# A change to a kernel

A Trainium2 kernel in raw Bass. Each change is traced through the code before it is run; then its result is given, and at the end why.

## The inputs

From the reference program:

~~~python
kernel_name = 'mk_adj_resnorm_d4_adj_r2_22e05a'
~~~

The reference program's inputs, by name, type and shape:

~~~text
x: float32 [4096, 128]
adj: float32 [4096, 4096]
L0_gnn_W_self: float32 [128, 128]
L0_gnn_W_neigh: float32 [128, 128]
L1_gnn_kernel: float32 [128, 128]
L1_gnn_bias: float32 [128]
L2_gnn_W1: float32 [128, 128]
L2_gnn_b1: float32 [128]
L2_gnn_W2: float32 [128, 128]
L2_gnn_b2: float32 [128]
L3_gnn_W: float32 [128, 128]
L3_gnn_b: float32 [128]
~~~

## The kernel

This version passes the check below.

~~~python
import concourse.bass as bass
from concourse import mybir
from contextlib import ExitStack
def kernel_body(
    nc: bass.Bass,
    adj_tiles: bass.AP,
    x_blocks: bass.AP,
    x_t: bass.AP,
    W_self: bass.AP,
    W_neigh: bass.AP,
    L1_kernel: bass.AP,
    L1_bias: bass.AP,
    W1: bass.AP,
    b1: bass.AP,
    W2: bass.AP,
    b2: bass.AP,
    L3_W: bass.AP,
    L3_b: bass.AP,
    out: bass.AP,
):
    fp32 = mybir.dt.float32
    fp32r = mybir.dt.float32r
    ALU = mybir.AluOpType
    ACT = mybir.ActivationFunctionType
    P = 128
    D = x_t.shape[0]
    N = x_t.shape[1]
    CHUNKS, TILES = adj_tiles.shape[0], adj_tiles.shape[1]
    CW = N // CHUNKS
    BPC = CW // P
    BPT = 2
    TW = BPT * CW
    PASSES = 6
    LAST = PASSES - 1
    RAW = 6
    SPLIT = 9
    BANKS = 8
    EPS = 1e-5
    NORM = [0, 1, 3, 5]
    ONE, BOTH, FIRST, SECOND, WHOLE = range(5)
    FIRST_ORDER = (
        [(0, i, q, WHOLE) for q in range(7) for i in (0, 1)]
        + [(0, 0, 7, WHOLE)] + [(0, 2, q, WHOLE) for q in range(5)] + [(0, 1, 7, WHOLE)]
        + [(0, 2, 5, WHOLE), (0, 3, 3, WHOLE), (0, 2, 6, WHOLE), (0, 3, 4, WHOLE), (0, 3, 5, WHOLE), (0, 2, 7, WHOLE)]
        + [(0, 3, 0, BOTH), (0, 3, 6, WHOLE), (0, 3, 1, BOTH), (0, 4, 4, WHOLE), (0, 4, 0, BOTH), (0, 3, 7, WHOLE),
           (0, 3, 2, BOTH), (0, 4, 5, WHOLE), (0, 4, 1, BOTH), (0, 4, 6, WHOLE), (0, 4, 2, BOTH), (0, 5, 5, WHOLE),
           (0, 5, 0, BOTH), (0, 4, 7, WHOLE), (0, 4, 3, BOTH)]
        + [(0, 5, 1, BOTH), (0, 5, 6, WHOLE), (0, 5, 2, BOTH), (0, 5, 3, BOTH),
           (0, 5, 7, WHOLE), (0, 5, 4, BOTH)]
        + [(0, 6, 6, WHOLE), (0, 6, 0, BOTH), (0, 6, 1, BOTH), (0, 6, 2, BOTH), (0, 6, 7, WHOLE), (0, 6, 3, BOTH),
           (0, 6, 4, BOTH), (0, 6, 5, BOTH)]
        + [(0, 7, q, BOTH) for q in range(5)]
        + [(0, 7, q, FIRST) for q in range(5, 7)] + [(0, 7, 7, WHOLE)] + [(0, 7, q, SECOND) for q in range(5, 7)]
        + [(1, 2, 2, ONE), (1, 3, 3, ONE), (1, 4, 4, ONE)]
    )
    NEXT_ORDER = (
        [(0, 1, 1, ONE), (0, 2, 1, ONE), (0, 0, 0, ONE), (0, 5, 5, ONE), (0, 1, 0, ONE), (0, 5, 6, ONE),
         (0, 2, 0, ONE), (0, 5, 7, ONE), (0, 4, 4, ONE)]
        + [(0, 3, 0, BOTH), (0, 4, 0, BOTH), (0, 3, 1, BOTH), (0, 4, 1, BOTH), (0, 3, 2, BOTH), (0, 6, 6, ONE),
           (0, 4, 2, BOTH), (0, 5, 0, BOTH), (0, 5, 1, BOTH), (0, 4, 3, BOTH), (0, 6, 7, ONE), (0, 5, 2, BOTH),
           (0, 5, 3, BOTH), (0, 6, 0, BOTH), (0, 6, 1, BOTH), (0, 5, 4, BOTH), (0, 6, 2, BOTH), (0, 6, 3, BOTH),
           (0, 7, 7, ONE), (0, 6, 4, BOTH), (0, 6, 5, BOTH)]
    )
    TAIL_ORDER = (
        [(0, 7, 0, BOTH), (0, 7, 1, BOTH), (1, 2, 2, ONE), (0, 7, 2, BOTH), (1, 3, 3, ONE)]
        + [(0, 7, q, FIRST) for q in range(3, 7)] + [(0, 7, q, SECOND) for q in range(3, 7)]
    )
    LAST_TAIL_ORDER = (
        [(1, 7, 7, ONE), (0, 7, 0, BOTH), (1, 3, 3, ONE), (1, 7, 6, ONE), (0, 7, 1, BOTH), (1, 2, 2, ONE),
         (1, 4, 3, ONE), (0, 7, 2, BOTH), (1, 7, 5, ONE), (1, 3, 2, ONE), (1, 4, 4, ONE), (1, 4, 2, ONE)]
        + [(0, 7, q, FIRST) for q in range(3, 7)] + [(0, 7, q, SECOND) for q in range(3, 7)]
    )
    LAST_ORDER = (
        [(0, 1, 1, ONE), (0, 2, 1, ONE), (0, 3, 1, WHOLE), (0, 5, 5, ONE), (0, 0, 0, ONE), (0, 5, 6, ONE),
         (0, 5, 7, ONE), (0, 1, 0, ONE), (0, 4, 1, WHOLE), (0, 5, 2, ONE), (0, 2, 0, ONE), (0, 5, 1, WHOLE),
         (0, 5, 3, ONE), (0, 3, 0, ONE), (0, 5, 4, ONE), (0, 4, 0, ONE), (0, 6, 6, ONE), (0, 6, 1, WHOLE),
         (0, 6, 7, ONE), (0, 5, 0, ONE), (0, 6, 3, ONE), (0, 6, 2, WHOLE), (0, 6, 4, ONE), (0, 7, 0, ONE),
         (0, 6, 5, ONE), (0, 6, 0, ONE), (0, 7, 2, WHOLE), (0, 7, 3, ONE), (0, 7, 1, WHOLE), (0, 7, 4, ONE)]
    )
    KEPT = [CHUNKS - 1 - q for q in (1, 2)]
    ORDERS = [FIRST_ORDER] + 3 * [NEXT_ORDER + TAIL_ORDER] + [NEXT_ORDER + LAST_TAIL_ORDER, LAST_ORDER]
    def chunk(p, i):
        return i if p % 2 == 0 else CHUNKS - 1 - i
    STEPS = []
    PRODUCTS = []
    for s in range(PASSES):
        for ahead, i, q, kind in ORDERS[s]:
            p = s + ahead
            if kind == SECOND:
                g = STEPS.index((p, chunk(p, i), chunk(p, q), 0, False))
                PRODUCTS += [(g, 1), (g + 1, 1)]
                continue
            if (p, chunk(p, i), chunk(p, q)) in [step[:3] for step in STEPS]:
                continue
            g = len(STEPS)
            whole = kind == WHOLE
            STEPS += [(p, chunk(p, i), chunk(p, q), h, whole) for h in range(2)]
            PRODUCTS += [(g, 0), (g + 1, 0)]
            if kind == BOTH:
                PRODUCTS += [(g, 1), (g + 1, 1)]
    TOTAL = len(STEPS)
    SPLIT_NO = {g: s for s, g in enumerate(g for g in range(TOTAL) if not STEPS[g][4])}
    SPLIT_STEP = list(SPLIT_NO)
    DEG_NO = {g: d for d, g in enumerate(g for g in range(TOTAL) if STEPS[g][0] == 0)}
    DEG_FIRST = {STEPS[g][1]: g for g in reversed(DEG_NO)}
    DEG_LAST = {STEPS[g][1]: g for g in DEG_NO}
    EARLY_NO = {g: e for e, g in enumerate(g for g, ahead in PRODUCTS if ahead)}
    LAST_USE = {g: at for at, (g, ahead) in enumerate(PRODUCTS)}
    RESIDUAL_FROM = max(DEG_NO) + 1
    SUM_OF = [(STEPS[g][0] + ahead, STEPS[g][1]) for g, ahead in PRODUCTS]
    BEGUN = {}
    ENDED = {}
    for at, key in enumerate(SUM_OF):
        BEGUN.setdefault(key, at)
        ENDED[key] = at
    FINISH = sorted(ENDED, key=ENDED.get)
    FINISH_NO = {key: m for m, key in enumerate(FINISH)}
    F_COUNT = [sum(1 - ahead for g, ahead in PRODUCTS[:ENDED[key] + 1]) for key in FINISH]
    FIRST_ENDED = [ENDED[key] for key in FINISH if key[0] == 0]
    PARTS = 8
    ROWS_AT = [
        11, 17, 38, 50, 63, 83, 108, 127
    ]
    DEGREES_AT = [
        30, 40, 52, 73, 97, 116, 144, 173
    ]
    WEIGHT_AT = [
        31, 43, 55, 75, 99, 119, 147, 175, 192, 196, 199, 219, 237, 259, 277, 303, 317, 321, 325, 347, 365, 387,
        405, 431, 445, 449, 453, 475, 493, 515, 533, 559, 573, 578, 582, 603, 621, 643, 661, 701, 720, 725, 731,
        738, 741, 749, 762, 768
    ]
    X_HI_AT = [
        422, 423, 424, 425, 427, 428, 429, 430
    ]
    SELF_AT = [
        426, 432, 436, 501, 598, 756, 822, 966
    ]
    SUM_AT = [
        431, 435, 470, 574, 710, 798, 950, 1062, 1174, 1206, 1238, 1342, 1422, 1518, 1598, 1694, 1790, 1822,
        1854, 1966, 2046, 2142, 2222, 2318, 2422, 2454, 2486, 2590, 2670, 2766, 2846, 2942, 3038, 3070, 3102,
        3214, 3294, 3390, 3470, 3678, 3774, 3814, 3877, 3918, 3956, 4021, 4102, 4145
    ]
    SILU_AT = 32 * [None] + [
        3054, 3094, 3126, 3222, 3302, 3398, 3478, 3686, 3813, 3838, 3886, 3958, 3982, 4038, 4142, 4146
    ]
    SCALE_AT = [
        433, 437, 502, 606, 757, 830, 973, 1102, None, None, None, None, None, None, None, None, None, None,
        None, None, None, None, None, None, None, None, None, None, None, None, None, None, None, None, None,
        None, None, None, None, None, 3837, 3878, 3957, 4022, 4054, 4101, 4144, 4147
    ]
    OP_HI_AT = [
        434, 438, 510, 630, 758, 854, 974, 1110, 1230, 1246, 1286, 1374, 1454, 1550, 1630, 1742, 1806, 1838,
        1870, 1974, 2054, 2150, 2230, 2326, 2478, 2501, 2502, 2622, 2702, 2798, 2878, 2990, 3062, 3101, 3134,
        3230, 3310, 3406, 3486, 3694
    ]
    X_LO_AT = [
        6, 38, 70, 102, 134, 166, 198, 230
    ]
    RDEG_AT = [
        262, 358, 446, 566, 686, 790, 918, 1046
    ]
    BIAS_AT = [
        278, 382, 470, 582, 702, 806, 926, 1062, 1182, 1197, 1238, 1342, 1422, 1518, 1598, 1694, 1790, 1822,
        1854, 1966, 2046, 2142, 2222, 2318, 2430, 2445, 2453, 2590, 2670, 2766, 2846, 2942, 3038, 3078, 3110,
        3214, 3294, 3390, 3470, 3678, 3782, 3821, 3878, 3956, 3957, 4022, 4134, 4145
    ]
    RESIDUAL_AT = 40 * [None] + [
        3814, 3838, 3886, 3958, 4021, 4054, 4142, 4146
    ]
    NORM_AT = [
        294, 398, 486, 590, 718, 814, 934, 1078, 1196, 1214, 1262, 1358, 1438, 1534, 1614, 1710, None, None,
        None, None, None, None, None, None, 2444, 2454, 2470, 2606, 2686, 2782, 2862, 2958, None, None, None,
        None, None, None, None, None, 3822, 3870, 3955, 4020, 4038, 4102, 4144, 4147
    ]
    OP_AT = [
        318, 422, 510, 614, 734, 830, 950, 1110, 1198, 1222, 1270, 1366, 1446, 1550, 1630, 1726, 1798, 1830,
        1862, 1974, 2054, 2150, 2230, 2326, 2446, 2462, 2494, 2614, 2694, 2798, 2878, 2974, 3062, 3102, 3134,
        3230, 3310, 3406, 3486, 3694
    ]
    END = max(u for u in SCALE_AT + NORM_AT if u) // PARTS + 1
    BANK = {}
    BEFORE = {}
    free = [(b, None) for b in range(BANKS)]
    held = []
    for at in range(WEIGHT_AT[-1] + 1):
        free += [(b, user) for until, b, user in held if until <= at]
        held = [h for h in held if h[0] > at]
        users = [("rows", m) for m in range(CHUNKS) if ROWS_AT[m] == at]
        users += [("z", m) for m in range(PASSES * CHUNKS) if (DEGREES_AT + WEIGHT_AT[CHUNKS:])[m] == at]
        users += [("sum", FINISH_NO[key]) for key in SUM_OF[at:at + 1] if BEGUN[key] == at]
        for user in users:
            BANK[user], BEFORE[user] = free.pop(0)
            kind, m = user
            until = {"rows": at + 4, "z": WEIGHT_AT[m] + 4, "sum": ENDED[FINISH[m]] + 3}[kind]
            held.append((until, BANK[user], user))
    ctx = ExitStack()
    with ctx:
        def sb(name, shape, dt=fp32):
            return ctx.enter_context(nc.sbuf_tensor(name, shape, dt))
        def pb(name, shape):
            return ctx.enter_context(nc.psum_tensor(name, shape, fp32))
        def sem(name):
            return ctx.enter_context(nc.semaphore(name))
        op_hi = sb("op_hi", [P, 2, N], fp32r)
        op_lo = sb("op_lo", [P, 2, N], fp32r)
        x_rows = sb("x_rows", [P, N])
        raw = sb("raw", [P, RAW, TW])
        adj_hi = sb("adj_hi", [P, SPLIT, TW], fp32r)
        adj_lo = sb("adj_lo", [P, SPLIT, TW], fp32r)
        deg_part = sb("deg_part", [P, 2, TW])
        deg_sum = sb("deg_sum", [P, CW])
        w_res = sb("w_res", [P, D])
        w_neigh = sb("w_neigh", [P, D])
        w_l1 = sb("w_l1", [P, D])
        w_1 = sb("w_1", [P, D])
        w_2 = sb("w_2", [P, D])
        w_3 = sb("w_3", [P, D])
        b_l1 = sb("b_l1", [P, D])
        b_1 = sb("b_1", [P, D])
        b_2 = sb("b_2", [P, D])
        b_3 = sb("b_3", [P, D])
        ident = sb("ident", [P, P])
        ones = sb("ones", [P, 1])
        minus_half = sb("minus_half", [P, BPC])
        xt = sb("xt", [P, CW])
        t_agg = sb("t_agg", [P, 2, CW])
        t_y = sb("t_y", [P, 2, CW])
        t_x = sb("t_x", [P, CW])
        t_aux = sb("t_aux", [P, CW])
        rdeg = sb("rdeg", [P, BPC])
        stats = sb("stats", [P, 2, BPC, 6])
        moments = sb("moments", [P, 2, BPC, 2])
        var_eps = sb("var_eps", [P, 2, BPC])
        rstd = sb("rstd", [P, 2, BPC])
        shift = sb("shift", [P, 2, BPC])
        acc = pb("acc", [P, BANKS, CW])
        WEIGHTS = [(w_res[:], W_self), (w_neigh[:], W_neigh), (w_l1[:], L1_kernel), (w_1[:], W1), (w_2[:], W2),
                   (w_3[:], L3_W), (b_l1[:], L1_bias.rearrange("d o -> (d o)").partition_broadcast(P)),
                   (b_1[:], b1.rearrange("d o -> (d o)").partition_broadcast(P)),
                   (b_2[:], b2.rearrange("d o -> (d o)").partition_broadcast(P)),
                   (b_3[:], L3_b.partition_broadcast(P))]
        W_OF = [w_neigh, w_l1, w_1, w_2, w_3, w_3]
        B_OF = [None, b_l1, b_1, b_2, b_3, b_3]
        x_loaded = [sem(f"x_loaded{k}") for k in range(CHUNKS)]
        raw_loaded = [sem(f"raw_loaded{s}") for s in range(RAW)]
        w_loaded = sem("w_loaded")
        xt_loaded = sem("xt_loaded")
        stored = sem("stored")
        ident_zeroed = sem("ident_zeroed")
        ident_ready = sem("ident_ready")
        ones_ready = sem("ones_ready")
        half_ready = sem("half_ready")
        w_res_ready = sem("w_res_ready")
        hi_ready = sem("hi_ready")
        lo_ready = sem("lo_ready")
        f_done = sem("f_done")
        e_done = sem("e_done")
        deg_step = sem("deg_step")
        deg_ready = sem("deg_ready")
        rows_done = sem("rows_done")
        rows_out = sem("rows_out")
        agg_out = sem("agg_out")
        deg_rows_done = sem("deg_rows_done")
        z_done = sem("z_done")
        deg_clip = sem("deg_clip")
        rdeg_ready = sem("rdeg_ready")
        res_ready = sem("res_ready")
        zb_ready = sem("zb_ready")
        silu_ready = sem("silu_ready")
        y_ready = sem("y_ready")
        stats_ready = sem("stats_ready")
        moments_ready = sem("moments_ready")
        var_ready = sem("var_ready")
        rstd_ready = sem("rstd_ready")
        shift_ready = sem("shift_ready")
        edge_norm_ready = sem("edge_norm_ready")
        norm_ready = sem("norm_ready")
        op_hi_ready = sem("op_hi_ready")
        op_ready = sem("op_ready")
        block = ctx.enter_context(nc.Block())
        def cols(t, c):
            return t[:, c * CW:(c + 1) * CW]
        def op_cols(t, p, c):
            return t[:, p % 2, c * CW:(c + 1) * CW]
        def op_block(t, p, j):
            return t[:, p % 2, j * P:(j + 1) * P]
        def rows4(t):
            return t.rearrange("p (b d) -> p b d", b=BPC)
        def kept(k):
            return deg_part[:, 0, KEPT.index(k) * CW:(KEPT.index(k) + 1) * CW]
        def hidden(c):
            return kept(c) if c in KEPT else t_x[:]
        def norm_no(m):
            return NORM.index(m // CHUNKS) * CHUNKS + m % CHUNKS
        def op_no(p, k):
            return k if p == 0 else CHUNKS + FINISH_NO[p - 1, k]
        def wait_raw(eng, g):
            eng.wait_ge(raw_loaded[g % RAW], 16 * (g // RAW + 1))
        def wait_split_used(eng, s):
            g = SPLIT_STEP[s]
            if g in EARLY_NO:
                eng.wait_ge(e_done, EARLY_NO[g] + 1)
            else:
                eng.wait_ge(f_done, g + 1)
        @block.sync
        def _(sp):
            def load_x(k):
                sp.dma_start(cols(x_rows, k), cols(x_blocks, k)).then_inc(x_loaded[k], 16)
            for g, (p, r, k, h, whole) in enumerate(STEPS):
                if g % 4 == 0 and g // 4 < CHUNKS:
                    load_x(g // 4)
                if g >= RAW:
                    before = g - RAW
                    if STEPS[before][4]:
                        sp.wait_ge(f_done, before + 1)
                    else:
                        sp.wait_ge(lo_ready, SPLIT_NO[before] + 1)
                    if before in DEG_NO:
                        sp.wait_ge(deg_step, DEG_NO[before] + 1)
                sp.dma_start(raw[:, g % RAW, :], adj_tiles[r, 2 * k + h]).then_inc(raw_loaded[g % RAW], 16)
        @block.tensor
        def _(pe):
            def take(user):
                if BEFORE[user] is not None:
                    kind, m = BEFORE[user]
                    if kind == "rows":
                        pe.wait_ge(rows_out, m + 1)
                    elif kind == "sum":
                        pe.wait_ge(agg_out, m + 1)
                    elif m < CHUNKS:
                        pe.wait_ge(y_ready, BPC * (m + 1))
                    else:
                        pe.wait_ge(zb_ready, m - CHUNKS + 1)
                return acc[:, BANK[user], :]
            def begin(at):
                key = SUM_OF[at]
                user = ("sum", FINISH_NO[key])
                first = BEGUN[key] == at
                return take(user) if first else acc[:, BANK[user], :], first, ENDED[key] == at
            def whole_step(at, g, k, h):
                bank, first, ends = begin(at)
                if SUM_OF[at][0] == 0:
                    pe.wait_ge(x_loaded[k], 16)
                    rows = cols(x_rows, k)
                else:
                    pe.wait_ge(op_ready, op_no(LAST, k) + 1)
                    rows = kept(k)
                wait_raw(pe, g)
                for b in range(BPT):
                    j = h * BPT + b
                    last = nc.tensor.matmul(bank, rows[:, j * P:(j + 1) * P], raw[:, g % RAW, b * CW:(b + 1) * CW],
                                            start=first and b == 0, stop=ends and b == BPT - 1)
                last.then_inc(f_done, 1)
            def split_step(at, g, p, k, h, done):
                bank, first, ends = begin(at)
                s = SPLIT_NO[g]
                pe.wait_ge(op_ready, op_no(p, k) + 1)
                pe.wait_ge(hi_ready, s + 1)
                for b in range(BPT):
                    j = k * BPC + h * BPT + b
                    a_hi = adj_hi[:, s % SPLIT, b * CW:(b + 1) * CW]
                    nc.tensor.matmul(bank, op_block(op_hi, p, j), a_hi, start=first and b == 0, stop=False)
                    nc.tensor.matmul(bank, op_block(op_lo, p, j), a_hi, start=False, stop=False)
                pe.wait_ge(lo_ready, s + 1)
                for b in range(BPT):
                    j = k * BPC + h * BPT + b
                    last = nc.tensor.matmul(bank, op_block(op_hi, p, j), adj_lo[:, s % SPLIT, b * CW:(b + 1) * CW],
                                            start=False, stop=ends and b == BPT - 1)
                last.then_inc(done, 1)
            def rows_of_x(m):
                pe.wait_ge(w_res_ready, 1)
                pe.wait_ge(xt_loaded, 16 * (m + 1))
                bank = take(("rows", m))
                for b in range(BPC):
                    last = nc.tensor.matmul(bank[:, b * D:(b + 1) * D], xt[:, b * P:(b + 1) * P], w_res[:],
                                            start=True, stop=True)
                last.then_inc(rows_done, 1)
            def degrees(m):
                pe.wait_ge(deg_ready, m + 1)
                bank = take(("z", m))
                for b in range(BPC):
                    last = nc.tensor.matmul(bank[:, b:b + 1], deg_sum[:, b * P:(b + 1) * P], ones[:], start=True,
                                            stop=True)
                last.then_inc(deg_rows_done, 1)
            def times_weight(m):
                p = FINISH[m][0]
                pe.wait_ge(agg_out, m + 1)
                if p == 0:
                    pe.wait_ge(deg_clip, m + 1)
                    bank = acc[:, BANK["z", m], :]
                else:
                    bank = take(("z", m))
                for b in range(BPC):
                    last = nc.tensor.matmul(bank[:, b * D:(b + 1) * D], t_agg[:, m % 2, b * P:(b + 1) * P],
                                            W_OF[p][:], start=True, stop=True)
                last.then_inc(z_done, 1)
            for at in range(WEIGHT_AT[-1] + 1):
                if at in DEGREES_AT:
                    degrees(DEGREES_AT.index(at))
                if at in WEIGHT_AT:
                    times_weight(WEIGHT_AT.index(at))
                if at in ROWS_AT:
                    if at == ROWS_AT[0]:
                        pe.wait_ge(ones_ready, 1)
                        pe.wait_ge(w_loaded, 16 * len(WEIGHTS))
                    rows_of_x(ROWS_AT.index(at))
                if at >= len(PRODUCTS):
                    continue
                g, ahead = PRODUCTS[at]
                p, r, k, h, whole = STEPS[g]
                if whole:
                    whole_step(at, g, k, h)
                else:
                    split_step(at, g, p + ahead, k, h, e_done if ahead else f_done)
        @block.scalar
        def _(act):
            def split_x(k):
                act.wait_ge(x_loaded[k], 16)
                nc.scalar.copy(op_cols(op_hi, 0, k), cols(x_rows, k)).then_inc(op_hi_ready, 1)
            def sum_out(m):
                key = FINISH[m]
                act.wait_ge(f_done, F_COUNT[m])
                if m > 1:
                    act.wait_ge(z_done, m - 1)
                nc.scalar.copy(t_agg[:, m % 2, :], acc[:, BANK["sum", m], :]).then_inc(agg_out, 1)
            def self_rows(m):
                act.wait_ge(rows_done, m + 1)
                if m > 0:
                    act.wait_ge(y_ready, BPC * m)
                nc.scalar.copy(t_aux[:], acc[:, BANK["rows", m], :]).then_inc(rows_out, 1)
                if m + 1 < CHUNKS:
                    xt_load(m + 1)
            def after(m, u):
                p, c = FINISH[m]
                if u == SUM_AT[m]:
                    sum_out(m)
                if p == 0 and u == SELF_AT[m]:
                    self_rows(m)
                if p == 4 and u == SILU_AT[m]:
                    act.wait_ge(zb_ready, m - CHUNKS + 1)
                    if m > 4 * CHUNKS:
                        act.wait_ge(op_ready, m + CHUNKS)
                    nc.scalar.activation(hidden(c), t_y[:, m % 2, :], ACT.Silu).then_inc(silu_ready, 1)
                if p == LAST and u == SILU_AT[m]:
                    act.wait_ge(zb_ready, m - CHUNKS + 1)
                    if m > LAST * CHUNKS:
                        act.wait_ge(y_ready, BPC * CHUNKS + m - 3 * CHUNKS)
                    nc.scalar.activation(t_aux[:], t_y[:, m % 2, :], ACT.Silu).then_inc(silu_ready, 1)
                if p in (0, LAST) and u == SCALE_AT[m]:
                    act.wait_ge(shift_ready, norm_no(m) % (2 * CHUNKS) + 1)
                    if p == 0 and m > 0:
                        act.wait_ge(op_ready, CHUNKS + m)
                    if m > LAST * CHUNKS:
                        act.wait_ge(stored, 16 * (m - LAST * CHUNKS))
                    for b in range(BPC):
                        blk = slice(b * D, (b + 1) * D)
                        nc.scalar.activation(t_x[:, blk], t_y[:, m % 2, blk], ACT.Identity, bias=shift[:, m % 2, b:b + 1],
                                             scale=rstd[:, m % 2, b:b + 1]).then_inc(edge_norm_ready, 1)
                if p < LAST and u == OP_HI_AT[m]:
                    dst = op_cols(op_hi, p + 1, c)
                    if p == 0:
                        act.wait_ge(edge_norm_ready, BPC * (m + 1))
                        nc.scalar.copy(dst, t_x[:]).then_inc(op_hi_ready, 1)
                    if p in (1, 3):
                        act.wait_ge(norm_ready, BPC * (m % CHUNKS + 1 + (CHUNKS if p == 3 else 0)))
                        nc.scalar.copy(dst, cols(x_rows, c)).then_inc(op_hi_ready, 1)
                    if p == 2:
                        act.wait_ge(zb_ready, m - CHUNKS + 1)
                        nc.scalar.activation(dst, t_y[:, m % 2, :], ACT.Relu).then_inc(op_hi_ready, 1)
                    if p == 4:
                        act.wait_ge(silu_ready, m - 4 * CHUNKS + 1)
                        nc.scalar.copy(dst, hidden(c)).then_inc(op_hi_ready, 1)
                if p == LAST and u == SCALE_AT[m]:
                    act.wait_ge(edge_norm_ready, BPC * (m - 4 * CHUNKS + 1))
                    act.dma_start(out[c * CW:(c + 1) * CW, :].rearrange("(b p) d -> p b d", p=P),
                                  rows4(t_x[:])).then_inc(stored, 16)
            def xt_load(m):
                if m > 0:
                    act.wait_ge(rows_done, m)
                act.dma_start(xt[:], cols(x_t, FINISH[m][1])).then_inc(xt_loaded, 16)
            for dst, src in WEIGHTS[:2]:
                act.dma_start(dst, src).then_inc(w_loaded, 16)
            xt_load(0)
            for dst, src in WEIGHTS[2:]:
                act.dma_start(dst, src).then_inc(w_loaded, 16)
            for u in range(END * PARTS):
                if u in X_HI_AT:
                    split_x(X_HI_AT.index(u))
                for m in range(PASSES * CHUNKS):
                    after(m, u)
                g = u // PARTS
                if u % PARTS == PARTS - 1 and g in SPLIT_NO:
                    s = SPLIT_NO[g]
                    wait_raw(act, g)
                    if s >= SPLIT:
                        wait_split_used(act, s - SPLIT)
                    nc.scalar.copy(adj_hi[:, s % SPLIT, :], raw[:, g % RAW, :]).then_inc(hi_ready, 1)
            act.wait_ge(stored, 16 * CHUNKS)
        @block.vector
        def _(dve):
            def split_x(k):
                dve.wait_ge(op_hi_ready, k + 1)
                nc.vector.tensor_tensor(op_cols(op_lo, 0, k), cols(x_rows, k), op_cols(op_hi, 0, k).bitcast(fp32),
                                        ALU.subtract).then_inc(op_ready, 1)
            def degree(g, r):
                wait_raw(dve, g)
                src = raw[:, g % RAW, :]
                sums = deg_part[:, r % 2, :]
                if g == DEG_FIRST[r]:
                    if r > 1:
                        dve.wait_ge(deg_ready, r - 1)
                    nc.vector.tensor_copy(sums, src).then_inc(deg_step, 1)
                else:
                    dve.wait_ge(deg_step, DEG_NO[g])
                    nc.vector.tensor_tensor(sums, sums, src, ALU.add).then_inc(deg_step, 1)
                if g == DEG_LAST[r]:
                    dve.wait_ge(deg_step, DEG_NO[g] + 1)
                    if r > 0:
                        dve.wait_ge(deg_rows_done, r)
                    nc.vector.tensor_tensor(deg_sum[:], sums[:, 0:CW], sums[:, CW:TW], ALU.add).then_inc(deg_ready, 1)
            def moments_of(m):
                v = norm_no(m)
                for b in range(BPC):
                    nc.vector.bn_stats(stats[:, m % 2, b, :], t_y[:, m % 2, b * D:(b + 1) * D]).then_inc(stats_ready, 1)
                dve.wait_ge(stats_ready, BPC * (v + 1))
                for b in range(BPC):
                    nc.vector.bn_aggr(moments[:, m % 2, b, :], stats[:, m % 2, b, :]).then_inc(moments_ready, 1)
                dve.wait_ge(moments_ready, BPC * (v + 1))
                nc.vector.tensor_scalar(var_eps[:, m % 2, :], moments[:, m % 2, :, 1], EPS, None, ALU.add).then_inc(var_ready, 1)
            def after(m, u):
                p, c = FINISH[m]
                y = t_y[:, m % 2, :]
                if p == 0 and u == RDEG_AT[m]:
                    dve.wait_ge(deg_rows_done, m + 1)
                    nc.vector.tensor_scalar(rdeg[:], acc[:, BANK["z", m], 0:BPC], 1.0, None, ALU.max).then_inc(deg_clip, 1)
                    dve.wait_ge(deg_clip, m + 1)
                    nc.vector.reciprocal(rdeg[:], rdeg[:]).then_inc(rdeg_ready, 1)
                if p == 0 and u == BIAS_AT[m]:
                    dve.wait_ge(rdeg_ready, m + 1)
                    if m > 1:
                        dve.wait_ge(edge_norm_ready, BPC * (m - 1))
                    dve.wait_ge(z_done, m + 1)
                    dve.wait_ge(rows_out, m + 1)
                    for b in range(BPC):
                        blk = slice(b * D, (b + 1) * D)
                        nc.vector.scalar_tensor_tensor(out=y[:, blk], in0=acc[:, BANK["z", m], blk], scalar=rdeg[:, b:b + 1],
                                                       in1=t_aux[:, blk], op0=ALU.mult,
                                                       op1=ALU.add).then_inc(y_ready, 1)
                    dve.wait_ge(y_ready, BPC * (m + 1))
                    moments_of(m)
                if p > 0 and u == BIAS_AT[m]:
                    dve.wait_ge(z_done, m + 1)
                    if m > LAST * CHUNKS + 1:
                        dve.wait_ge(edge_norm_ready, BPC * (m - 4 * CHUNKS - 1))
                    nc.vector.tensor_tensor(rows4(y), rows4(acc[:, BANK["z", m], :]),
                                            B_OF[p][:].unsqueeze(1).broadcast_to([P, BPC, D]),
                                            ALU.add).then_inc(zb_ready, 1)
                if p in (1, 3) and u == BIAS_AT[m]:
                    dve.wait_ge(zb_ready, m - CHUNKS + 1)
                    if p == 1:
                        dve.wait_ge(res_ready, m - CHUNKS + 1)
                    nc.vector.scalar_tensor_tensor(out=y, in0=y, scalar=0.0, in1=cols(x_rows, c), op0=ALU.max,
                                                   op1=ALU.add).then_inc(y_ready, 1)
                    dve.wait_ge(y_ready, BPC * CHUNKS + norm_no(m) - CHUNKS + 1)
                    moments_of(m)
                if p == LAST and u == RESIDUAL_AT[m]:
                    dve.wait_ge(silu_ready, m - 4 * CHUNKS + 1)
                    nc.vector.tensor_tensor(y, t_aux[:], cols(x_rows, c), ALU.add).then_inc(y_ready, 1)
                    dve.wait_ge(y_ready, BPC * CHUNKS + norm_no(m) - CHUNKS + 1)
                    moments_of(m)
                if p in (0, LAST) and u == NORM_AT[m]:
                    dve.wait_ge(rstd_ready, norm_no(m) + 1)
                    nc.vector.scalar_tensor_tensor(out=shift[:, m % 2, :], in0=moments[:, m % 2, :, 0], scalar=-1.0, in1=rstd[:, m % 2, :],
                                                   op0=ALU.mult, op1=ALU.mult).then_inc(shift_ready, 1)
                if p in (1, 3) and u == NORM_AT[m]:
                    dve.wait_ge(rstd_ready, norm_no(m) + 1)
                    for b in range(BPC):
                        nc.vector.tensor_scalar(x_rows[:, c * CW + b * D:c * CW + (b + 1) * D],
                                                y[:, b * D:(b + 1) * D], moments[:, m % 2, b, 0:1], rstd[:, m % 2, b:b + 1],
                                                ALU.subtract, ALU.mult).then_inc(norm_ready, 1)
                if p < LAST and u == OP_AT[m]:
                    dve.wait_ge(op_hi_ready, m + CHUNKS + 1)
                    hi = op_cols(op_hi, p + 1, c).bitcast(fp32)
                    lo = op_cols(op_lo, p + 1, c)
                    if p in (1, 3):
                        nc.vector.tensor_tensor(lo, cols(x_rows, c), hi, ALU.subtract).then_inc(op_ready, 1)
                    if p == 2:
                        nc.vector.scalar_tensor_tensor(out=lo, in0=y, scalar=0.0, in1=hi, op0=ALU.max,
                                                       op1=ALU.subtract).then_inc(op_ready, 1)
                    if p in (0, 4):
                        nc.vector.tensor_tensor(lo, hidden(c) if p else t_x[:], hi, ALU.subtract).then_inc(op_ready, 1)
            for u in range(END * PARTS):
                if u in X_LO_AT:
                    split_x(X_LO_AT.index(u))
                for m in range(PASSES * CHUNKS):
                    after(m, u)
                if u % PARTS < PARTS - 1:
                    continue
                g = u // PARTS
                if g == 4:
                    dve.wait_ge(ident_ready, 1)
                    dve.wait_ge(w_loaded, 16 * len(WEIGHTS))
                    nc.vector.tensor_tensor(w_res[:], w_res[:], ident[:], ALU.add).then_inc(w_res_ready, 1)
                if g in SPLIT_NO:
                    s = SPLIT_NO[g]
                    dve.wait_ge(hi_ready, s + 1)
                    nc.vector.tensor_tensor(adj_lo[:, s % SPLIT, :], raw[:, g % RAW, :],
                                            adj_hi[:, s % SPLIT, :].bitcast(fp32), ALU.subtract).then_inc(lo_ready, 1)
                if g in DEG_NO:
                    degree(g, STEPS[g][1])
        @block.gpsimd
        def _(pool):
            nc.gpsimd.memset(ident[:], 0.0).then_inc(ident_zeroed, 1)
            pool.wait_ge(ident_zeroed, 1)
            nc.gpsimd.affine_select(out=ident[:], in_=ident[:], compare_op=ALU.not_equal, fill=1.0, base=0,
                                    pattern=[[-1, P]], channel_multiplier=1).then_inc(ident_ready, 1)
            nc.gpsimd.memset(ones[:], 1.0).then_inc(ones_ready, 1)
            nc.gpsimd.memset(minus_half[:], -0.5).then_inc(half_ready, 1)
            pool.wait_ge(half_ready, 1)
            for m in range(len(NORM) * CHUNKS):
                if CHUNKS <= m < 2 * CHUNKS:
                    c = FINISH[m][1]
                    if m == CHUNKS:
                        pool.wait_ge(f_done, RESIDUAL_FROM)
                        pool.wait_ge(op_ready, 2 * CHUNKS)
                    nc.gpsimd.tensor_tensor(cols(x_rows, c), op_cols(op_hi, 1, c).bitcast(fp32),
                                            op_cols(op_lo, 1, c).bitcast(fp32), ALU.add).then_inc(res_ready, 1)
                pool.wait_ge(var_ready, m + 1)
                nc.gpsimd.tensor_tensor(rstd[:, m % 2, :], var_eps[:, m % 2, :], minus_half[:], ALU.pow).then_inc(rstd_ready, 1)
def kernel(x, adj, L0_gnn_W_self, L0_gnn_W_neigh, L1_gnn_kernel, L1_gnn_bias, L2_gnn_W1, L2_gnn_b1, L2_gnn_W2,
           L2_gnn_b2, L3_gnn_W, L3_gnn_b):
    import numpy as _np
    import concourse.bacc as _bacc
    from concourse import mybir as _mybir
    from concourse.bass_utils import run_bass_kernel_spmd as _run
    P, CW, BPT = 128, 512, 2
    x, adj = _np.asarray(x), _np.asarray(adj)
    n, d = x.shape
    tiles = adj.T.reshape(n // (BPT * P), BPT, P, n // CW, CW).transpose(3, 0, 2, 1, 4)
    arrays = {
        "adj_tiles": tiles.reshape(n // CW, n // (BPT * P), P, BPT * CW),
        "x_blocks": x.reshape(n // P, P, d).transpose(1, 0, 2).reshape(P, n * d // P),
        "x_t": x.T,
        "W_self": L0_gnn_W_self, "W_neigh": L0_gnn_W_neigh, "L1_kernel": L1_gnn_kernel,
        "L1_bias": _np.asarray(L1_gnn_bias).reshape(d, 1), "W1": L2_gnn_W1,
        "b1": _np.asarray(L2_gnn_b1).reshape(d, 1), "W2": L2_gnn_W2, "b2": _np.asarray(L2_gnn_b2).reshape(d, 1),
        "L3_W": L3_gnn_W, "L3_b": _np.asarray(L3_gnn_b),
    }
    arrays = {name: _np.ascontiguousarray(a) for name, a in arrays.items()}
    nc = _bacc.Bacc("TRN2", target_bir_lowering=False, num_devices=1)
    args = [nc.dram_tensor(name, a.shape, _mybir.dt.from_np(a.dtype), kind="ExternalInput").ap()
            for name, a in arrays.items()]
    args.append(nc.dram_tensor("out", (n, d), _mybir.dt.float32, kind="ExternalOutput").ap())
    kernel_body(nc, *args)
    r = _run(nc, [arrays], core_ids=[0])
    return r.results[0]["out"]
~~~

## The check

Each version is built for the chip and then run in the instruction-level simulator with its race detector on. The run must end, and the outputs must be finite and agree with the reference within bounds. A version can fail by a data race, a semaphore race, a deadlock, NaN or inf, wrong values, a read of memory that it has not written, or a refusal by the build. The simulator fills memory that was never written with NaN and refuses most reads of bytes that still belong to an earlier tile.

## Change 1, to the kernel above

~~~diff
--- before.py
+++ after.py
@@ -41,16 +41,16 @@
     FIRST_ORDER = (
         [(0, i, q, WHOLE) for q in range(7) for i in (0, 1)]
         + [(0, 0, 7, WHOLE)] + [(0, 2, q, WHOLE) for q in range(5)] + [(0, 1, 7, WHOLE)]
-        + [(0, 2, 5, WHOLE), (0, 3, 3, WHOLE), (0, 2, 6, WHOLE), (0, 3, 4, WHOLE), (0, 3, 5, WHOLE), (0, 2, 7, WHOLE)]
-        + [(0, 3, 0, BOTH), (0, 3, 6, WHOLE), (0, 3, 1, BOTH), (0, 4, 4, WHOLE), (0, 4, 0, BOTH), (0, 3, 7, WHOLE),
-           (0, 3, 2, BOTH), (0, 4, 5, WHOLE), (0, 4, 1, BOTH), (0, 4, 6, WHOLE), (0, 4, 2, BOTH), (0, 5, 5, WHOLE),
-           (0, 5, 0, BOTH), (0, 4, 7, WHOLE), (0, 4, 3, BOTH)]
+        + [(0, 2, 5, WHOLE), (0, 3, 3, WHOLE), (0, 2, 6, WHOLE), (0, 3, 4, WHOLE), (0, 4, 4, ONE), (0, 2, 7, WHOLE)]
+        + [(0, 3, 0, BOTH), (0, 4, 5, ONE), (0, 3, 1, BOTH), (0, 4, 0, BOTH), (0, 3, 5, WHOLE), (0, 4, 1, BOTH), (0, 3, 6, ONE),
+           (0, 3, 2, BOTH), (0, 4, 6, ONE), (0, 3, 7, WHOLE), (0, 4, 2, BOTH), (0, 5, 5, WHOLE),
+           (0, 5, 0, BOTH), (0, 4, 7, ONE), (0, 4, 3, BOTH)]
         + [(0, 5, 1, BOTH), (0, 5, 6, WHOLE), (0, 5, 2, BOTH), (0, 5, 3, BOTH),
            (0, 5, 7, WHOLE), (0, 5, 4, BOTH)]
-        + [(0, 6, 6, WHOLE), (0, 6, 0, BOTH), (0, 6, 1, BOTH), (0, 6, 2, BOTH), (0, 6, 7, WHOLE), (0, 6, 3, BOTH),
-           (0, 6, 4, BOTH), (0, 6, 5, BOTH)]
-        + [(0, 7, q, BOTH) for q in range(5)]
-        + [(0, 7, q, FIRST) for q in range(5, 7)] + [(0, 7, 7, WHOLE)] + [(0, 7, q, SECOND) for q in range(5, 7)]
+        + [(0, 6, 6, WHOLE), (0, 6, 0, BOTH),(0, 7, 7, ONE), (0, 6, 1, BOTH),(0, 7, 0, BOTH), (0, 6, 2, BOTH), (0, 6, 7, ONE), (0, 7, 1, BOTH),(0, 6, 3, BOTH),
+           (0, 7, 2, BOTH),(0, 6, 4, BOTH), (0, 7, 3, BOTH),(0, 6, 5, BOTH)]
+        + [(0, 7, q, BOTH) for q in (4,)]
+        + [(0, 7, q, FIRST) for q in range(5, 7)] + [(0, 7, q, SECOND) for q in range(5, 7)]
         + [(1, 2, 2, ONE), (1, 3, 3, ONE), (1, 4, 4, ONE)]
     )
     NEXT_ORDER = (
@@ -101,12 +101,19 @@
     TOTAL = len(STEPS)
     SPLIT_NO = {g: s for s, g in enumerate(g for g in range(TOTAL) if not STEPS[g][4])}
     SPLIT_STEP = list(SPLIT_NO)
-    DEG_NO = {g: d for d, g in enumerate(g for g in range(TOTAL) if STEPS[g][0] == 0)}
+    ACC = [4, 7]
+    PACE = [
+        46, 47, 49, 51, 53, 55, 57, 59, 61, 63, 65, 66, 68, 70, 72, 74, 78, 80, 82, 84, 86, 89, 91, 93, 95,
+        97, 100, 102, 104, 106, 108, 111
+    ]
+    DEG_HOME = [0, 1, 0, 1, 0, 1, 1, 0]
+    DEG_AFTER = [None, None, 0, 1, 2, 3, 5, 4]
+    DEG_NO = {g: d for d, g in enumerate(g for g in range(TOTAL) if STEPS[g][0] == 0 and STEPS[g][1] not in ACC)}
     DEG_FIRST = {STEPS[g][1]: g for g in reversed(DEG_NO)}
     DEG_LAST = {STEPS[g][1]: g for g in DEG_NO}
     EARLY_NO = {g: e for e, g in enumerate(g for g, ahead in PRODUCTS if ahead)}
     LAST_USE = {g: at for at, (g, ahead) in enumerate(PRODUCTS)}
-    RESIDUAL_FROM = max(DEG_NO) + 1
+    RESIDUAL_FROM = 1 + max(g for g in range(TOTAL) if STEPS[g][0] == 0)
     SUM_OF = [(STEPS[g][0] + ahead, STEPS[g][1]) for g, ahead in PRODUCTS]
     BEGUN = {}
     ENDED = {}
@@ -119,63 +126,69 @@
     FIRST_ENDED = [ENDED[key] for key in FINISH if key[0] == 0]
     PARTS = 8
     ROWS_AT = [
-        11, 17, 38, 50, 63, 83, 108, 127
+        21, 27, 38, 50, 64, 92, 108, 127
     ]
     DEGREES_AT = [
-        30, 40, 52, 73, 97, 116, 144, 173
+        29, 39, 53, 84, 90, 116, 165, 169
     ]
     WEIGHT_AT = [
-        31, 43, 55, 75, 99, 119, 147, 175, 192, 196, 199, 219, 237, 259, 277, 303, 317, 321, 325, 347, 365, 387,
-        405, 431, 445, 449, 453, 475, 493, 515, 533, 559, 573, 578, 582, 603, 621, 643, 661, 701, 720, 725, 731,
-        738, 741, 749, 762, 768
+        31, 43, 56, 85, 99, 119, 166, 175, 192, 196, 200, 219, 237, 259, 277, 303, 317, 321, 326, 347, 365, 387,
+        405, 431, 445, 449, 453, 475, 493, 515, 533, 559, 573, 578, 581, 603, 621, 643, 661, 701, 720, 725, 731,
+        737, 741, 749, 762, 768
     ]
     X_HI_AT = [
-        422, 423, 424, 425, 427, 428, 429, 430
+        391, 392, 393, 394, 395, 396, 398, 399
     ]
     SELF_AT = [
-        426, 432, 436, 501, 598, 756, 822, 966
+        397, 401, 405, 486, 630, 726, 814, 1054
     ]
     SUM_AT = [
-        431, 435, 470, 574, 710, 798, 950, 1062, 1174, 1206, 1238, 1342, 1422, 1518, 1598, 1694, 1790, 1822,
-        1854, 1966, 2046, 2142, 2222, 2318, 2422, 2454, 2486, 2590, 2670, 2766, 2846, 2942, 3038, 3070, 3102,
-        3214, 3294, 3390, 3470, 3678, 3774, 3814, 3877, 3918, 3956, 4021, 4102, 4145
+        400, 404, 470, 629, 710, 798, 1038, 1070, 1190, 1222, 1254, 1342, 1422, 1518, 1598, 1694, 1790, 1822,
+        1862, 1966, 2046, 2142, 2222, 2318, 2422, 2454, 2486, 2590, 2670, 2766, 2846, 2942, 3038, 3070, 3101,
+        3214, 3294, 3390, 3470, 3678, 3774, 3822, 3877, 3918, 3956, 4021, 4110, 4145
     ]
     SILU_AT = 32 * [None] + [
-        3054, 3094, 3126, 3222, 3302, 3398, 3478, 3686, 3813, 3838, 3886, 3958, 3982, 4038, 4142, 4146
+        3054, 3100, 3126, 3222, 3302, 3398, 3478, 3686, 3814, 3838, 3886, 3958, 3982, 4038, 4142, 4146
     ]
     SCALE_AT = [
-        433, 437, 502, 606, 757, 830, 973, 1102, None, None, None, None, None, None, None, None, None, None,
+        402, 406, 517, 638, 757, 830, 1068, 1110, None, None, None, None, None, None, None, None, None, None,
         None, None, None, None, None, None, None, None, None, None, None, None, None, None, None, None, None,
-        None, None, None, None, None, 3837, 3878, 3957, 4022, 4054, 4101, 4144, 4147
+        None, None, None, None, None, 3837, 3878, 3957, 4022, 4054, 4109, 4144, 4147
     ]
     OP_HI_AT = [
-        434, 438, 510, 630, 758, 854, 974, 1110, 1230, 1246, 1286, 1374, 1454, 1550, 1630, 1742, 1806, 1838,
-        1870, 1974, 2054, 2150, 2230, 2326, 2478, 2501, 2502, 2622, 2702, 2798, 2878, 2990, 3062, 3101, 3134,
+        403, 414, 518, 646, 758, 838, 1069, 1118, 1246, 1262, 1278, 1374, 1454, 1550, 1630, 1742, 1806, 1846,
+        1886, 1974, 2054, 2150, 2230, 2326, 2478, 2501, 2502, 2622, 2702, 2798, 2878, 2990, 3062, 3102, 3134,
         3230, 3310, 3406, 3486, 3694
     ]
     X_LO_AT = [
         6, 38, 70, 102, 134, 166, 198, 230
     ]
     RDEG_AT = [
-        262, 358, 446, 566, 686, 790, 918, 1046
+        262, 350, 454, 606, 638, 790, 1037, 1054
     ]
     BIAS_AT = [
-        278, 382, 470, 582, 702, 806, 926, 1062, 1182, 1197, 1238, 1342, 1422, 1518, 1598, 1694, 1790, 1822,
-        1854, 1966, 2046, 2142, 2222, 2318, 2430, 2445, 2453, 2590, 2670, 2766, 2846, 2942, 3038, 3078, 3110,
-        3214, 3294, 3390, 3470, 3678, 3782, 3821, 3878, 3956, 3957, 4022, 4134, 4145
+        286, 382, 470, 614, 702, 798, 1046, 1070, 1198, 1213, 1229, 1342, 1422, 1518, 1598, 1694, 1790, 1822,
+        1862, 1966, 2046, 2142, 2222, 2318, 2430, 2445, 2453, 2590, 2670, 2766, 2846, 2942, 3038, 3078, 3102,
+        3214, 3294, 3390, 3470, 3678, 3782, 3830, 3878, 3956, 3957, 4022, 4134, 4145
     ]
     RESIDUAL_AT = 40 * [None] + [
         3814, 3838, 3886, 3958, 4021, 4054, 4142, 4146
     ]
     NORM_AT = [
-        294, 398, 486, 590, 718, 814, 934, 1078, 1196, 1214, 1262, 1358, 1438, 1534, 1614, 1710, None, None,
+        302, 398, 502, 630, 718, 814, 1062, 1086, 1212, 1228, 1246, 1358, 1438, 1534, 1614, 1710, None, None,
         None, None, None, None, None, None, 2444, 2454, 2470, 2606, 2686, 2782, 2862, 2958, None, None, None,
-        None, None, None, None, None, 3822, 3870, 3955, 4020, 4038, 4102, 4144, 4147
+        None, None, None, None, None, 3829, 3870, 3955, 4020, 4038, 4102, 4144, 4147
     ]
     OP_AT = [
-        318, 422, 510, 614, 734, 830, 950, 1110, 1198, 1222, 1270, 1366, 1446, 1550, 1630, 1726, 1798, 1830,
-        1862, 1974, 2054, 2150, 2230, 2326, 2446, 2462, 2494, 2614, 2694, 2798, 2878, 2974, 3062, 3102, 3134,
+        326, 414, 510, 646, 734, 838, 1069, 1118, 1214, 1230, 1262, 1366, 1446, 1550, 1630, 1726, 1798, 1838,
+        1878, 1974, 2054, 2150, 2230, 2326, 2446, 2462, 2494, 2614, 2694, 2798, 2878, 2974, 3062, 3101, 3126,
         3230, 3310, 3406, 3486, 3694
+    ]
+    POW_AT = [
+        0, 0, 4, 16, 20, 25, 32, 32
+    ]
+    DEGSUM_AT = 4 * [None] + [
+        629, None, None, 1038
     ]
     END = max(u for u in SCALE_AT + NORM_AT if u) // PARTS + 1
     BANK = {}
@@ -256,6 +269,7 @@
         f_done = sem("f_done")
         e_done = sem("e_done")
         deg_step = sem("deg_step")
+        deg_landed = [sem(f"deg_landed{b}") for b in range(BPT)]
         deg_ready = sem("deg_ready")
         rows_done = sem("rows_done")
         rows_out = sem("rows_out")
@@ -505,19 +519,22 @@
             def degree(g, r):
                 wait_raw(dve, g)
                 src = raw[:, g % RAW, :]
-                sums = deg_part[:, r % 2, :]
+                sums = deg_part[:, DEG_HOME[r], :]
                 if g == DEG_FIRST[r]:
-                    if r > 1:
-                        dve.wait_ge(deg_ready, r - 1)
+                    if DEG_AFTER[r] is not None:
+                        dve.wait_ge(deg_ready, DEG_AFTER[r] + 1)
                     nc.vector.tensor_copy(sums, src).then_inc(deg_step, 1)
                 else:
                     dve.wait_ge(deg_step, DEG_NO[g])
                     nc.vector.tensor_tensor(sums, sums, src, ALU.add).then_inc(deg_step, 1)
                 if g == DEG_LAST[r]:
                     dve.wait_ge(deg_step, DEG_NO[g] + 1)
-                    if r > 0:
-                        dve.wait_ge(deg_rows_done, r)
-                    nc.vector.tensor_tensor(deg_sum[:], sums[:, 0:CW], sums[:, CW:TW], ALU.add).then_inc(deg_ready, 1)
+                    degree_sum(r)
+            def degree_sum(r):
+                sums = deg_part[:, DEG_HOME[r], :]
+                if r > 0:
+                    dve.wait_ge(deg_rows_done, r)
+                nc.vector.tensor_tensor(deg_sum[:], sums[:, 0:CW], sums[:, CW:TW], ALU.add).then_inc(deg_ready, 1)
             def moments_of(m):
                 v = norm_no(m)
                 for b in range(BPC):
@@ -530,6 +547,10 @@
             def after(m, u):
                 p, c = FINISH[m]
                 y = t_y[:, m % 2, :]
+                if p == 0 and u == DEGSUM_AT[m]:
+                    for b in range(BPT):
+                        dve.wait_ge(deg_landed[b], 16 * 2 * CHUNKS * (ACC.index(c) + 1))
+                    degree_sum(c)
                 if p == 0 and u == RDEG_AT[m]:
                     dve.wait_ge(deg_rows_done, m + 1)
                     nc.vector.tensor_scalar(rdeg[:], acc[:, BANK["z", m], 0:BPC], 1.0, None, ALU.max).then_inc(deg_clip, 1)
@@ -617,7 +638,24 @@
             nc.gpsimd.memset(ones[:], 1.0).then_inc(ones_ready, 1)
             nc.gpsimd.memset(minus_half[:], -0.5).then_inc(half_ready, 1)
             pool.wait_ge(half_ready, 1)
+            def landing_degree(n):
+                r, t = ACC[n // (2 * CHUNKS)], n % (2 * CHUNKS)
+                if t == 0:
+                    pool.wait_ge(deg_ready, DEG_AFTER[r] + 1)
+                pool.wait_ge(f_done, PACE[n] + 1)
+                for b in range(BPT):
+                    part = slice(b * CW, (b + 1) * CW)
+                    if t == 0:
+                        nc.gpsimd.dma_start(deg_part[:, DEG_HOME[r], part], adj_tiles[r, t][:, part]).then_inc(deg_landed[b], 16)
+                    else:
+                        pool.wait_ge(deg_landed[b], 16 * n)
+                        nc.gpsimd.dma_start(deg_part[:, DEG_HOME[r], part], adj_tiles[r, t][:, part],
+                                            accum_op=ALU.add).then_inc(deg_landed[b], 16)
+            landed = 0
             for m in range(len(NORM) * CHUNKS):
+                while landed < len(PACE) and (m >= CHUNKS or landed < POW_AT[m]):
+                    landing_degree(landed)
+                    landed += 1
                 if CHUNKS <= m < 2 * CHUNKS:
                     c = FINISH[m][1]
                     if m == CHUNKS:
~~~

### Trace

1. Hunks in order.
   - FIRST_ORDER: pass-0 steps reordered. (4,4), (4,5), (4,6), (4,7), (3,6), (6,7), (7,7) become ONE (split), and rows 6 and 7 interleave.
   - ACC, PACE, DEG_HOME, DEG_AFTER: rows 4 and 7 leave DEG_NO. RESIDUAL_FROM is recomputed.
   - ROWS_AT, DEGREES_AT, WEIGHT_AT: they feed the BANK/BEFORE allocator over `acc`'s 8 banks.
   - Other *_AT tables: program order on ACT and DVE. POW_AT and DEGSUM_AT are new.
   - `deg_landed[2]`: new semaphores.
   - `degree` / `degree_sum` / `after`: `deg_part` halves, `deg_sum`, `deg_ready`.
   - Pool: `landing_degree`, accumulating DMAs into `deg_part[:, 0, :]`.

2. Step numbers. Each entry but a SECOND one makes two steps. (2,7) is g=52,53; (3,0) 54,55; (3,7) 72,73; (5,5) 76,77; (5,4) 94,95; (6,6) 96,97; (6,0) 98,99; (7,7) 100,101; (6,1) 102,103; (7,0) 104,105; (6,5) 120,121; (7,6) 126,127. The maximum pass-0 step is 127, so RESIDUAL_FROM = 128, as before.

3. Product numbers: index = g + 2 × (BOTH entries before).
   - (6,6) has 12 before it: 120, 121.
   - (6,0): 122..125, its early half from 124.
   - (7,7): 126, 127.
   - (7,0): 132..135, early half from 134.
   - (6,5) has 21 before it: 162..165, so (0,6) ends at 163.
   - (0,5) ends at 117, and (0,7) ends at 173.
   - These agree with WEIGHT_AT 119, 166, 175. The total before the three pass-1 entries is 128 + 46 + 4 = 178, unchanged by the reorder.

4. Degree slots. Do homes collide? Home 0 serves rows 0, 2, 4, 7 and home 1 serves rows 1, 3, 5, 6. `deg_ready` rises in row order: g=29, 41, 53, 73, then u=629 (row 4), g=95, g=121, u=1038 (row 7). Row 4's first DMA waits `deg_ready` ≥ 3 (row 2 read), row 7's waits ≥ 5 (row 4 read), and row 6 waits ≥ 6. Each reader precedes its overwriter through `dve.wait_ge(deg_ready, DEG_AFTER[r] + 1)` or its Pool counterpart.

5. Accumulating DMAs. The Trainium skill's DMA page allows accumulate only from GpSimd and warns that an accumulate loses any write landing in between. Landing n waits `deg_landed[b]` ≥ 16·n, all of the earlier ones on that half. n=1 waits 16, n=15 waits 240, n=17 waits 272; n=16 is plain and follows `deg_ready` ≥ 5, which itself follows 256 on both halves. DVE waits 256, then 512. The two halves are disjoint columns with separate semaphores. No loss there.

6. Early Pool ordering: can POW_AT block? pow(2) follows 4 landings (f_done ≥ 52, `deg_ready` ≥ 3 from g=53), needed by DVE at u=502. pow(3) follows 16 landings, f_done ≥ 75. That is product 84, issued by PE before `times_weight(3)` at 85. DVE at 629 needs that and `deg_rows_done` ≥ 4, from `degrees(3)` at 84. The early section moves.

7. First trips of the rows path. `rows_of_x(0)` at 21 needs w_res (DVE g=4) and xt. ACT reaches `self_rows(0)` at 397 after split_x(5), whose x_loaded[5] is issued at SP g=20. `degrees(0)` at 29 needs DVE g=29, loaded once f_done ≥ 24. `degrees(1)` at 39 needs g=41, loaded once f_done ≥ 36. PE has those counts by then.

8. Bank allocator from 119 on. Held: (0,5) until 120, (1,3), (1,4), (1,5), z5 (116, until 119+4=123). Rows6 (108) was released at 112 and z4 at 103. Three banks are free: f1, f2, f3.
   - 120: (0,5)'s bank is appended; (0,6) takes f1.
   - 123: z5's bank is appended.
   - 124: (1,6) takes f2.
   - 126: (0,7) takes f3.
   - 127: rows7 takes (0,5)'s bank.
   - 131: rows7's bank is appended. Queue: z5's, rows7's.
   - 134: (1,7) takes z5's bank.
   - 165: z6 is requested. (0,6) is held until 163+3 = 166, so it is not yet back. Held are (0,6), (0,7), (1,3)..(1,7), seven banks. The only free one is rows7's.

   So `BEFORE["z", 6] = ("rows", 7)`.

9. What does that cost? `degrees(6)` calls `take(("z", 6))`, which runs `pe.wait_ge(rows_out, m + 1)` with m=7, i.e. rows_out ≥ 8. The eighth increment comes only from `self_rows(7)` on ACT (u=1054), which first runs `act.wait_ge(y_ready, BPC * m)` = 28.

10. Who raises y_ready to 28? Pass 0 gives 4 per m, so m=0..5 give 24, and m=6 must add four. On DVE that is BIAS_AT[6]=1046, behind `dve.wait_ge(z_done, m + 1)` = 7 and, earlier, RDEG_AT[6]=1037 with deg_rows_done ≥ 7. deg_rows_done 7 is the increment of `degrees(6)` itself; z_done 7 is `times_weight(6)` at 166, behind 165 in PE's order. Other `y_ready` increments (m=7 at 1070, passes 1, 3, 5 at u ≥ 1198) are later in DVE's stream.

11. Did the former tables meet this? There z6 was asked for at 144. (0,7) had not begun by 127: 120 took f1, 124 f2, rows7 f3, leaving (0,5)'s bank at the head for z6. Its BEFORE was a sum, already copied out. The interleaving of rows 6 and 7 together with the late 165 creates the new dependency.

12. Remaining: z7 at 169 gets (0,6)'s bank, waiting agg_out ≥ 7, which ACT could supply. No user asks while `free` is empty: at most 8 are held. The landings have no cycle of their own found here.

13. Forecast. The cycle PE `degrees(6)` → rows_out 8 → ACT `self_rows(7)` → y_ready 28 → DVE RDEG/BIAS of m=6 → PE `degrees(6)` rests on fixed tables and in-order streams, so it holds on every schedule. No data fault was found before it. The run is expected to stop in deadlock.

Verdict before the run: it deadlocks (chance of passing: 4 in 100).

### Result

The version deadlocked.

~~~text
DeadlockException: Deadlock detected!
simulate(): machine quiescent with 26 timeline(s) still parked — deadlock:
  Core 0: PE waits for ACT, ACT waits for PE.
  Core 0: PE is stuck at I-2490 (Matmult, kernel.py:396): rows_out (Sem131) is 7 and must be >= 8. ACT I-8467 (TensorCopy, kernel.py:444) would add 1, but comes 2 instructions after I-8464, where ACT is stuck.
  Core 0: ACT is stuck at I-8464 (TensorCopy
~~~

## Trying a fix

Steps 8 to 10 found it: PE at `rows_out` 7, needing 8, is `take(("z", 6))`. ACT I-8467 is likely `self_rows(7)`'s copy. I-8464's wait is cut; likely the g=130 split, needing product 165's `e_done`. A repair must keep z6 off the bank of rows 7.

~~~diff
--- before.py
+++ after.py
@@ -127,5 +127,5 @@
     PARTS = 8
     ROWS_AT = [
-        21, 27, 38, 50, 64, 92, 108, 127
+        21, 27, 38, 50, 64, 92, 108, 170
     ]
     DEGREES_AT = [
~~~

z6 at 165 inherits z5's bank and needs `y_ready` 24. z7 at 169 inherits (0,6)'s bank. Rows 7 at 170 takes z6's bank, released at that index, and needs `y_ready` 28, which DVE gives after `times_weight(6)`. ACT then copies at u=1054, before `times_weight(7)` at 175. The queue is momentarily empty after 170, but nobody asks before 174. The later retimed tables, never reached so far, are the main risk. Chance of passing: 81 in 100.

The patched version passed the check.

The run confirms that the bank order was the fault, and that the later retimed tables end correctly in the simulator; the patched version was not run on a chip. The patch cures it and keeps the landings and reordering. It adds one order: from 170 on, PE's products wait behind `BIAS_AT[6]`. "A repair must keep z6 off the bank of rows 7" is too strong: a second `t_aux` buffer, if room is made for it in SBUF, with an earlier `self_rows(7)` could also break both waits.

## Why change 1 failed

The rule is that a bank's next user may wait only on work that needs neither that user nor anything that PE issues after it. The queue `free.pop(0)` decides who waits on whom from the tables alone. In the former order neither (0,7) nor (1,7) held a bank yet when z6 asked at 144, so an older sum's bank was free. A chip would hang too (not run): by the code these are plain semaphore waits in in-order streams.

The trace in hindsight. The forecast was right. Steps 8 and 9 decide it. Step 9 says `self_rows(7)` "first runs `act.wait_ge(y_ready, BPC * m)`"; `act.wait_ge(rows_done, m + 1)` stands before it. Step 13's cycle through `y_ready` 28 is real in the code, but ACT parks earlier, before `self_rows(7)`, likely at step 130's copy. The trace never examined that `adj_hi` reuse. Step 12's doubt about the landings is settled for the simulator: the patched version keeps them. The product counts 120, 126, 134, 163 and 173 recount correctly. Step 11 is half wrong: the late 165 is not needed. With this order and `rows` 7 at 127, z6 asked for at 144 would also get `rows` 7's bank, because (1,7) takes z5's bank at 134 and (0,6) is held until 166. No step rested on left-out lines.

To carry over. When a change reorders a static schedule whose PSUM banks come from a replayed free list, recompute each user's predecessor. Then follow the evacuating engine's stream up to the release, buffer-reuse waits included, for anything the blocked PE must still issue.
